# A change to a kernel

A Trainium2 kernel in raw Bass. Each change is traced through the code before it is run; then its result is given, and at the end why.

## The inputs

From the reference program:

~~~python
kernel_name = 'mk_metaformer_d1_conv_nchw256_r2_1e14a9'
~~~

The reference program's inputs, by name, type and shape:

~~~text
x: float32 [32, 128, 56, 56]
L0_conv_w: float32 [128, 128, 3, 3]
L0_conv_b: float32 [128]
L0_conv_gamma: float32 [128]
L0_conv_beta: float32 [128]
L0_ffn_attention_mask: float32 [8, 1, 1, 2048]
L0_ffn_wr: float32 [128, 1]
L0_ffn_br: float32 [1]
L0_ffn_w1: float32 [128, 512]
L0_ffn_b1: float32 [512]
L0_ffn_w2: float32 [512, 128]
L0_ffn_b2: float32 [128]
~~~

## The kernel

This version passes the check below.

~~~python
import numpy as np
import concourse.bass as bass
from concourse import mybir
from contextlib import ExitStack
C = 128
SIDE = 56
TOK = SIDE * SIDE
ROWS = 8
T = ROWS * SIDE
NCH = TOK // T
TAPS = 9
PAD = SIDE + 2
TILE = 112
NT = TOK // TILE
TPG = T // TILE
HID = 512
NB = HID // C
TOP = max(1, int(0.5 * TOK)) - 1
CAND = 16
SUB = C // CAND
SLEN = TOK // SUB
ROUNDS = 8
MR_ROWS, MR_COLS = 98, 32
EPS = 1e-5
K_ID, K_CEN, K_SAME, K_FLAG, K_STRI, K_TRIU, K_ONES, K_CIDX, K_MHALF, K_END = (
    0, 128, 256, 384, 512, 640, 672, 800, 801, 801 + NT)
def constants():
    t = np.zeros((C, K_END), np.float32)
    p, q = np.arange(C)[:, None], np.arange(C)[None, :]
    t[:, K_ID:K_ID + C] = p == q
    t[:, K_CEN:K_CEN + C] = (p == q) - 1.0 / C
    t[:, K_SAME:K_SAME + C] = p % CAND == q % CAND
    t[:, K_FLAG:K_FLAG + C] = (p >= 1) & (p < CAND)
    t[:, K_STRI:K_STRI + C] = p < q
    t[:, K_TRIU:K_TRIU + MR_COLS] = p <= q[:, :MR_COLS]
    t[:, K_ONES:K_ONES + C] = 1.0
    t[:, K_CIDX] = np.arange(C) % CAND
    t[:, K_MHALF:K_END] = -0.5
    return t
POS = 2 * NB * NCH
TRANSPOSE_AT = [0, 2, 4, 8, 10, 12, 14]
WROW_AT = 6
VAR_AT = 15
STAT_AT = 22
NORM_AT = [29, 33, 37, 41, 45, 49, 53]
OUT_AT = [3, 7, 11, 15, 19, 24, 27]
COUNT_AT = [17, 21, 26, 30, 35, 39, 44, 48]
INDEX_AT = [18, 23, 27, 32, 36, 41, 45, 50]
MASK_AT = 52
SCAN_AT = 54
RELU_AT = [12, 18, 24, 30, 36, 42, 48]
SPLIT = {1: "dve", 3: "pool"}
def block_kernel(nc, consts, x_in, cw_in, cb_in, gamma_in, beta_in, wr_in, br_in, w1_in, b1_in,
                 w2_in, b2_in, out, n_img):
    f32, f32r = mybir.dt.float32, mybir.dt.float32r
    bf16, f16, i32 = mybir.dt.bfloat16, mybir.dt.float16, mybir.dt.int32
    ALU = mybir.AluOpType
    ACT = mybir.ActivationFunctionType
    AX = mybir.AxisListType
    x_v = x_in.rearrange("b c h w -> (b c) (h w)")
    out_v = out.rearrange("b c h w -> (b c) (h w)")
    y_dram = nc.dram_tensor("y_int", [n_img * C, TOK], f16).ap()
    w_dram = nc.dram_tensor("w_row", [n_img, TOK], f32).ap()
    with ExitStack() as ctx:
        def sb(name, shape, dt):
            return ctx.enter_context(nc.sbuf_tensor(name, shape, dt))
        def sem(name):
            return ctx.enter_context(nc.semaphore(name))
        kt = sb("kt", [C, K_END], f32)
        ident = kt[:, K_ID:K_ID + C]
        centre_r = sb("centre_r", [C, C], f32r)
        ones_r = sb("ones_r", [C, C], f32r)
        cwT = sb("cwT", [C, TAPS, C], bf16)
        w1_h = sb("w1_h", [C, HID], f32r)
        w1_l = sb("w1_l", [C, HID], f32r)
        w2_f = sb("w2_f", [C, NB, C], f32)
        w2_h = sb("w2_h", [C, NB, C], f32r)
        w2_l = sb("w2_l", [C, NB, C], f32r)
        b1c = sb("b1c", [C, NB], f32)
        cols = sb("cols", [C, 8], f32)
        cb_c, gamma_c, beta_c, b2_c, wr_c, br_c = (cols[:, i:i + 1] for i in range(6))
        wsel_h = sb("wsel_h", [C, 2 * C], f32r)
        wsel_l = sb("wsel_l", [C, 2 * C], f32r)
        sm = sb("sm", [C, 32], f32)
        (wr2, bound2, bound, half, abs_sum, bn_ve, bn_r, mean_y, bias_d) = (sm[:, i:i + 1] for i in range(9))
        wmean = sm[:, 16:16 + TAPS]
        bn_mv = sm[:, 26:28]
        ident_b = sb("ident_b", [C, C], bf16)
        steps = sb("steps", [C, ROUNDS], f32)
        candc = sb("candc", [C, ROUNDS], f32)
        neg_b = sb("neg_b", [C, 1], f32)
        cand0 = sb("cand0", [C, 1], f32)
        alpha = sb("alpha", [C, 1], f32)
        bn_s = sb("bn_s", [C, 1], f32)
        bn_t = sb("bn_t", [C, 1], f32)
        xb = [sb(f"xb{b}", [C, TOK], f32) for b in range(2)]
        y16 = [sb(f"y16{b}", [C, TOK], f16) for b in range(2)]
        base = [sb(f"base{b}", [C, TOK], f32) for b in range(2)]
        yo = [sb(f"yo{b}", [C, TOK], f32) for b in range(2)]
        th = sb("th", [C, TOK], f32r)
        tl = sb("tl", [C, TOK], f32r)
        sg = [yo[b][:, 0:PAD * PAD // 2].bitcast(bf16).rearrange("p (r w) -> p r w", w=PAD) for b in range(2)]
        bnst = base[0][:, 0:n_img * NCH * 6].rearrange("p (g s) -> p g s", s=6)
        xh = [th[:, b * T:(b + 1) * T] for b in range(2)]
        xl = [tl[:, b * T:(b + 1) * T] for b in range(2)]
        zr = [sb(f"zr{b}", [C, T], f32) for b in range(2)]
        ur = [sb(f"ur{b}", [C, T], f32) for b in range(2)]
        tr = [sb(f"tr{b}", [C, T], f32) for b in range(2)]
        hs = [sb(f"hs{b}", [C, NB, T], f32) for b in range(2)]
        hh = [sb(f"hh{b}", [C, len(SPLIT), T], f32r) for b in range(2)]
        hl = [sb(f"hl{b}", [C, len(SPLIT), T], f32r) for b in range(2)]
        cw, cwc = (h[:, :, :].rearrange("p a b -> p (a b)")[:, 0:C * TAPS] for h in hs)
        cwa = base[1][:, 0:C * TAPS]
        cws = base[1][:, C * TAPS:C * TAPS * 3 // 2].bitcast(bf16).rearrange("o (t i) -> o t i", i=C)
        w1_f = base[1][:, 2 * C * TAPS:2 * C * TAPS + HID]
        rows = sb("rows", [C, TOK], f32r)
        st = sb("st", [TILE, NT, 6], f32)
        stw = sb("stw", [TILE, 6, NT], f32)
        rm = sb("rm", [TILE, 2, NT], f32)
        rms = sb("rms", [NT, 2, 2, TILE], f32r)
        wrow = sb("wrow", [NCH, T], f32)
        wse = sb("wse", [C, SLEN], f32)
        junk = sb("junk", [C, SLEN], bf16)
        wk = sb("wk", [MR_ROWS, MR_COLS], f32)
        mk = sb("mk", [MR_ROWS, 8, MR_COLS], f32)
        mks = sb("mks", [MR_ROWS, 2, MR_COLS], f32r)
        et = sb("et", [MR_COLS, MR_ROWS], f32)
        srch = sb("srch", [C, 8], f32)
        lo_c, cand_c, rowg_c, rowe_c, off_c = (srch[:, i:i + 1] for i in range(5))
        srch16 = sb("srch16", [C, 2], f16)
        cnt_c, flag_c = srch16[:, 0:1], srch16[:, 1:2]
        same_b = sb("same_b", [C, C], f16)
        flag_b = sb("flag_b", [C, C], f16)
        ps = ctx.enter_context(nc.psum_tensor("ps", [C, 8, 512], f32))
        H_BANK, Y_BANK, T_BANK, BC0, BC1 = 0, 4, 5, 6, 7
        CEN_BANK, CONV_BANK = 0, 2
        ties_sb = mk[:, 2, :]
        cnt_ps = ps[:, T_BANK, 0:1]
        idx_ps = ps[:, T_BANK, 1:2]
        off_ps = ps[0:MR_ROWS, T_BANK, T:T + 1]
        params_in = sem("params_in")
        prep = sem("prep")
        prep_pool = sem("prep_pool")
        wr2_ready = sem("wr2_ready")
        wr2_summed = sem("wr2_summed")
        bound_ready = sem("bound_ready")
        bound_rooted = sem("bound_rooted")
        cw_centred = sem("cw_centred")
        abs_summed = sem("abs_summed")
        cw_signed = sem("cw_signed")
        cw_transposed = sem("cw_transposed")
        tables_ready = sem("tables_ready")
        var_bn_ready = sem("var_bn_ready")
        bn_rooted = sem("bn_rooted")
        cw_ready = sem("cw_ready")
        border_clear = sem("border_clear")
        x_in_s = [sem(f"x_in{b}") for b in range(2)]
        xh_ready = sem("xh_ready")
        split_ready = sem("split_ready")
        centred = sem("centred")
        signed = sem("signed")
        conv_done = sem("conv_done")
        y_copied = sem("y_copied")
        bn_taken = sem("bn_taken")
        y_saved = [sem(f"y_saved{b}") for b in range(2)]
        coef_ready = sem("coef_ready")
        xy_in = [sem(f"xy_in{b}") for b in range(2)]
        relu_ready = sem("relu_ready")
        x1_ready = sem("x1_ready")
        transposed = sem("transposed")
        stats_taken = sem("stats_taken")
        stat_step = sem("stat_step")
        var_ready = sem("var_ready")
        rstd_ready = sem("rstd_ready")
        mr_ready = sem("mr_ready")
        stat_rows = sem("stat_rows")
        rms_h = sem("rms_h")
        rms_ready = sem("rms_ready")
        norm_rows_in = sem("norm_rows_in")
        bc_stats = sem("bc_stats")
        u_ready = sem("u_ready")
        t_ready = sem("t_ready")
        base_ready = sem("base_ready")
        th_ready = sem("th_ready")
        tl_ready = sem("tl_ready")
        w_done = sem("w_done")
        w_taken = sem("w_taken")
        w_saved = sem("w_saved")
        w_search_in = sem("w_search_in")
        w_mask_in = sem("w_mask_in")
        search_dve = sem("search_dve")
        search_pe = sem("search_pe")
        search_step = sem("search_step")
        mask_step = sem("mask_step")
        ties_ready = sem("ties_ready")
        ties_t = sem("ties_t")
        ties_copied = sem("ties_copied")
        ties_scanned = sem("ties_scanned")
        gate_ready = sem("gate_ready")
        gate_rows_in = sem("gate_rows_in")
        bc_gate = sem("bc_gate")
        h_done = sem("h_done")
        gelu_done = sem("gelu_done")
        hh_ready = sem("hh_ready")
        hl_ready = {e: sem(f"hl_ready_{e}") for e in set(SPLIT.values())}
        y_done = sem("y_done")
        y_taken = sem("y_taken")
        gated = sem("gated")
        out_ready = sem("out_ready")
        out_saved = [sem(f"out_saved{b}") for b in range(2)]
        def wait_count(eng, semaphore, value):
            if not (isinstance(value, int) and value <= 0):
                eng.wait_ge(semaphore, value)
        def pairs(eng, body, first, last, lo, hi):
            for n in range(lo, first):
                body(n, n % 2)
            turns = (last - first) // 2
            with eng.Fori(0, turns) as k:
                body(k * 2 + first, first % 2)
                body(k * 2 + (first + 1), (first + 1) % 2)
            for n in range(first + 2 * turns, hi):
                body(n, n % 2)
        def is_int(n):
            return isinstance(n, int)
        def has(n, low=0, high=n_img):
            return not is_int(n) or low <= n < high
        def cut(t, c, size=T):
            return t[:, c * size:(c + 1) * size]
        def low_hidden(eng, ops, n, b, c, j):
            g, s = n * NCH + c, sorted(SPLIT).index(j)
            eng.wait_ge(hh_ready, g * len(SPLIT) + s + 1)
            ops.tensor_tensor(hl[(b + c) % 2][:, s, :], hs[(b + c) % 2][:, j, :],
                              hh[(b + c) % 2][:, s, :].bitcast(f32), ALU.subtract).then_inc(hl_ready[SPLIT[j]], 1)
        P1 = (1, n_img - 1)
        P2 = (1, n_img - 3)
        block = ctx.enter_context(nc.Block())
        @block.sync
        def _(sp):
            sp.dma_start(kt[:, :], consts).then_inc(params_in, 16)
            sp.dma_start(cw, cw_in.rearrange("o i h w -> o (i h w)")).then_inc(params_in, 16)
            for n in range(2):
                sp.dma_start(xb[n][:, :], x_v[n * C:(n + 1) * C, :]).then_inc(x_in_s[n], 16)
            for i, p in enumerate((cb_in, gamma_in, beta_in, b2_in)):
                sp.dma_start(cols[:, i:i + 1], p.rearrange("(c a) -> c a", a=1)).then_inc(params_in, 16)
            sp.dma_start(wr_c, wr_in).then_inc(params_in, 16)
            sp.dma_start(br_c, br_in.rearrange("(a n) -> a n", a=1).to_broadcast([C, 1])).then_inc(params_in, 16)
            for j in range(NB):
                sp.dma_start(b1c[:, j:j + 1], b1_in[j * C:(j + 1) * C].rearrange("(c a) -> c a", a=1)
                             ).then_inc(params_in, 16)
            sp.dma_start(w1_f, w1_in).then_inc(params_in, 16)
            sp.dma_start(w2_f[:, :, :], w2_in.rearrange("(n p) d -> p n d", p=C)).then_inc(params_in, 16)
            def phase1(n, b):
                if has(n + 2):
                    sp.wait_ge(split_ready, (n + 1) * NCH)
                    sp.dma_start(xb[b][:, :], x_v[bass.ds((n + 2) * C, C), :]).then_inc(x_in_s[b], 16)
                sp.wait_ge(y_copied, (n + 1) * NCH)
                sp.dma_start(y_dram[bass.ds(n * C, C), :], y16[b][:, :]).then_inc(y_saved[b], 16)
            pairs(sp, phase1, 1, n_img - 2, 0, n_img)
            def load(n, b):
                sp.dma_start(xb[b][:, :], x_v[bass.ds(n * C, C), :]).then_inc(xy_in[b], 16)
                sp.dma_start(y16[b][:, :], y_dram[bass.ds(n * C, C), :]).then_inc(xy_in[b], 16)
            for b in range(2):
                sp.wait_ge(y_saved[b], 16 * (n_img // 2))
            sp.wait_ge(bn_taken, n_img * NCH)
            load(0, 0)
            def phase2(n, b):
                if has(n):
                    sp.wait_ge(w_taken, n + 1)
                    sp.dma_start(w_dram[bass.ds(n, 1), :].rearrange("a (c t) -> (a c) t", t=T),
                                 wrow[:, :]).then_inc(w_saved, 16)
                    sp.wait_ge(w_saved, (n + 1) * 16)
                    w_n = w_dram[bass.ds(n, 1), :]
                    sp.dma_start(wse[:, :], w_n.rearrange("a (s t) -> s a t", s=SUB).to_broadcast([SUB, CAND, SLEN])
                                 ).then_inc(w_search_in, 16)
                    sp.dma_start(wk[:, :], w_n.rearrange("a (r t) -> (a r) t", t=MR_COLS)).then_inc(w_mask_in, 16)
                if has(n + 1):
                    sp.wait_ge(rms_ready, n + 2)
                    for q in range(2):
                        for s in range(2):
                            sp.dma_start(rows[32 * q + s:32 * q + s + 1, :].bitcast(f32)
                                         .rearrange("a (j p) -> a j p", p=TILE),
                                         rms[:, s, q, :].bitcast(f32)).then_inc(norm_rows_in, 16)
                if has(n - 1):
                    sp.wait_ge(out_ready, n * NCH)
                    sp.dma_start(out_v[bass.ds((n - 1) * C, C), :], yo[1 - b][:, :]).then_inc(out_saved[1 - b], 16)
                if has(n):
                    sp.wait_ge(gate_ready, n + 1)
                    for s in range(2):
                        sp.dma_start(rows[64 + s:65 + s, :].bitcast(f32)
                                     .rearrange("a (r t) -> a r t", t=MR_COLS),
                                     mks[:, s, :].bitcast(f32)).then_inc(gate_rows_in, 16)
                if has(n + 3):
                    if has(n + 1):
                        sp.wait_ge(base_ready, (n + 2) * NCH)
                    load(n + 3, 1 - b)
            pairs(sp, phase2, 1, n_img - 3, -2, n_img + 1)
            for b in range(2):
                sp.wait_ge(out_saved[b], 16 * (n_img // 2))
        @block.gpsimd
        def _(pool):
            nc.gpsimd.memset(wsel_h[:, :].bitcast(f32), 0.0).then_inc(prep_pool, 1)
            nc.gpsimd.memset(wsel_l[:, :].bitcast(f32), 0.0).then_inc(prep_pool, 1)
            pool.wait_ge(bound_ready, 1)
            nc.gpsimd.tensor_tensor(bound, bound2, half, ALU.pow).then_inc(bound_rooted, 1)
            pool.wait_ge(var_bn_ready, 1)
            nc.gpsimd.tensor_tensor(bn_r, bn_ve, kt[:, K_MHALF:K_MHALF + 1], ALU.pow).then_inc(bn_rooted, 1)
            def residual(n, b, c):
                pool.wait_ge(relu_ready, n * NCH + c + 1)
                nc.gpsimd.tensor_tensor(cut(xb[b], c), cut(xb[b], c), zr[(b + c) % 2][:, :],
                                        ALU.add).then_inc(x1_ready, 1)
            def low_part(n, b, c):
                pool.wait_ge(th_ready, n * NCH + c + 1)
                nc.gpsimd.tensor_tensor(cut(tl, c), tr[(b + c) % 2][:, :], cut(th, c).bitcast(f32),
                                        ALU.subtract).then_inc(tl_ready, 1)
            def phase2(n, b):
                for pos in range(POS + 1):
                    slot, j = divmod(pos, 2 * NB)
                    if pos < POS and SPLIT.get(j - 1) == "pool" and has(n):
                        low_hidden(pool, nc.gpsimd, n, b, slot, j - 1)
                    if pos == VAR_AT + 1 and has(n + 1):
                        pool.wait_ge(var_ready, n + 2)
                        nc.gpsimd.tensor_tensor(rm[:, 0, :], stw[:, 5, :], kt[0:TILE, K_MHALF:K_END],
                                                ALU.pow).then_inc(rstd_ready, 1)
                    if pos in RELU_AT and has(n + 2):
                        residual(n + 2, b, RELU_AT.index(pos))
                    if pos - 1 in NORM_AT and has(n + 1):
                        c = NORM_AT.index(pos - 1)
                        if has(n):
                            pool.wait_ge(h_done, (n * NCH + c + 1) * NB)
                        low_part(n + 1, 1 - b, c)
            pairs(pool, phase2, *P2, -2, n_img + 1)
        @block.scalar
        def _(act):
            act.wait_ge(cw_centred, 1)
            nc.scalar.activation(cwa, cwc, ACT.Abs, accum_out=abs_sum).then_inc(abs_summed, 1)
            nc.scalar.activation(cws, cwc.rearrange("o (i t) -> o t i", t=TAPS),
                                 ACT.Sign).then_inc(cw_signed, 1)
            for t in range(TAPS):
                act.wait_ge(cw_transposed, t + 1)
                nc.scalar.activation(cwT[:, t, :], ps[:, t % 2, 0:C // 2].bitcast(bf16),
                                     ACT.Copy).then_inc(cw_ready, 1)
            def sign(n, b, c):
                g = n * NCH + c
                act.wait_ge(centred, g + 1)
                if c == 0:
                    if has(n - 2):
                        act.wait_ge(conv_done, (n - 1) * NCH)
                    if is_int(n) and n == 0:
                        act.wait_ge(border_clear, 2)
                bank = CEN_BANK + (b + c) % 2
                nc.scalar.activation(sg[b][:, 1 + c * ROWS:1 + (c + 1) * ROWS, 1:1 + SIDE],
                                     ps[:, bank, 0:T].rearrange("p (r w) -> p r w", w=SIDE),
                                     ACT.Sign).then_inc(signed, 1)
            for c in range(NCH):
                sign(0, 0, c)
            def phase1(n, b):
                for c in range(NCH):
                    act.wait_ge(conv_done, n * NCH + c + 1)
                    if c == 0 and has(n - 2):
                        act.wait_ge(y_saved[b], (n - b) * 8)
                        act.wait_ge(bn_taken, (n - 1) * NCH)
                    nc.scalar.activation(cut(y16[b], c), ps[:, CONV_BANK + (b + c) % 2, 0:T],
                                         ACT.Copy).then_inc(y_copied, 1)
                    if has(n + 1):
                        sign(n + 1, 1 - b, c)
            pairs(act, phase1, 3, n_img - 1, 0, n_img)
            act.wait_ge(coef_ready, 2)
            def phase2(n, b):
                for pos in range(POS + 1):
                    slot, j = divmod(pos, 2 * NB)
                    if pos < POS and j < NB and has(n):
                        g = n * NCH + slot
                        act.wait_ge(h_done, g * NB + j + 1)
                        if j == 0:
                            wait_count(act, y_done, g - 1)
                        nc.scalar.activation(hs[(b + slot) % 2][:, j, :], ps[:, H_BANK + j, 0:T],
                                             ACT.Gelu_apprx_tanh, bias=b1c[:, j:j + 1]).then_inc(gelu_done, 1)
                        if j in SPLIT:
                            nc.scalar.activation(hh[(b + slot) % 2][:, sorted(SPLIT).index(j), :],
                                                 ps[:, H_BANK + j, 0:T], ACT.Gelu_apprx_tanh,
                                                 bias=b1c[:, j:j + 1]).then_inc(hh_ready, 1)
                    if j == 2 * NB - 1 and (has(n) and slot > 0 or slot == 0 and has(n - 1)):
                        c = (slot - 1) % NCH
                        m, mb = (n, b) if slot > 0 else (n - 1, 1 - b)
                        act.wait_ge(y_done, m * NCH + c + 1)
                        if c == 0 and has(m - 2):
                            act.wait_ge(out_saved[mb], (m - mb) * 8)
                        nc.scalar.activation(cut(yo[mb], c), ps[:, Y_BANK, 0:T], ACT.Identity,
                                             bias=b2_c).then_inc(y_taken, 1)
                    if pos in RELU_AT and has(n + 2):
                        c = RELU_AT.index(pos)
                        g = (n + 2) * NCH + c
                        if c == 0:
                            act.wait_ge(xy_in[b], (n + 2 - b) * 16 + 32)
                        wait_count(act, x1_ready, g - 1)
                        nc.scalar.activation(zr[(b + c) % 2][:, :], cut(y16[b], c), ACT.Relu,
                                             bias=bn_t[:, :], scale=bn_s[:, :]).then_inc(relu_ready, 1)
                    if pos - 1 in NORM_AT and has(n + 1):
                        c = NORM_AT.index(pos - 1)
                        if has(n):
                            act.wait_ge(h_done, (n * NCH + c + 1) * NB)
                        act.wait_ge(t_ready, (n + 1) * NCH + c + 1)
                        nc.scalar.activation(cut(th, c), tr[(1 - b + c) % 2][:, :],
                                             ACT.Copy).then_inc(th_ready, 1)
            pairs(act, phase2, 3, n_img - 3, -2, n_img + 1)
        @block.vector
        def _(dve):
            done = [0]
            def link(ins):
                done[0] += 1
                ins.then_inc(prep, 1)
                dve.wait_ge(prep, done[0])
            V = nc.vector
            for b in range(2):
                V.memset(sg[b], 0.0).then_inc(border_clear, 1)
            dve.wait_ge(params_in, 16 * N_PARAMS)
            V.tensor_copy(centre_r[:, :], kt[:, K_CEN:K_CEN + C]).then_inc(tables_ready, 1)
            def split(n, b, c):
                g = n * NCH + c
                if c == 0:
                    dve.wait_ge(x_in_s[b], (n - b) * 8 + 16)
                wait_count(dve, centred, g - 1)
                V.tensor_copy(xh[(b + c) % 2][:, :], cut(xb[b], c)).then_inc(xh_ready, 1)
            def split_low(n, b, c):
                dve.wait_ge(xh_ready, n * NCH + c + 1)
                V.tensor_tensor(xl[(b + c) % 2][:, :], cut(xb[b], c), xh[(b + c) % 2][:, :].bitcast(f32),
                                ALU.subtract).then_inc(split_ready, 1)
            link(V.tensor_reduce(wmean, cw.rearrange("o (i t) -> o t i", t=TAPS), AX.X, ALU.add))
            link(V.tensor_scalar(wmean, wmean, 1.0 / C, None, ALU.mult))
            cw3 = cw.rearrange("o (i t) -> o i t", t=TAPS)
            cwc3 = cwc.rearrange("o (i t) -> o i t", t=TAPS)
            for t in range(TAPS):
                last = V.tensor_scalar(cwc3[:, :, t], cw3[:, :, t], wmean[:, t:t + 1], -1.0, ALU.subtract, ALU.max)
            link(last)
            V.tensor_scalar(cwc, cwc, 1.0, None, ALU.min).then_inc(cw_centred, 1)
            V.tensor_copy(ident_b[:, :], ident).then_inc(tables_ready, 1)
            V.tensor_tensor(wr2, wr_c, wr_c, ALU.mult).then_inc(wr2_ready, 1)
            V.memset(half, 0.5)
            V.tensor_copy(same_b[:, :], kt[:, K_SAME:K_SAME + C])
            V.tensor_copy(flag_b[:, :], kt[:, K_FLAG:K_FLAG + C])
            V.tensor_copy(w1_h[:, :], w1_f)
            V.tensor_copy(w2_h[:, :, :], w2_f[:, :, :])
            V.tensor_copy(ones_r[:, :], kt[:, K_ONES:K_ONES + C])
            dve.wait_ge(prep_pool, 2)
            link(V.tensor_copy(wsel_h[:, C:C + 1], wr_c))
            V.tensor_tensor(w1_l[:, :], w1_f, w1_h[:, :].bitcast(f32), ALU.subtract)
            V.tensor_tensor(w2_l[:, :, :], w2_f[:, :, :], w2_h[:, :, :].bitcast(f32), ALU.subtract)
            link(V.tensor_tensor(wsel_l[:, C:C + 1], wr_c, wsel_h[:, C:C + 1].bitcast(f32), ALU.subtract))
            dve.wait_ge(wr2_summed, 1)
            V.tensor_scalar(bound2, ps[:, BC0, 0:1], float(C), 1e-30, ALU.mult, ALU.add).then_inc(bound_ready, 1)
            link(V.scalar_tensor_tensor(lo_c, br_c, -1.0, br_c, ALU.mult, ALU.max))
            dve.wait_ge(bound_rooted, 1)
            link(V.tensor_tensor(bound, bound, lo_c, ALU.add))
            link(V.tensor_scalar(bound.bitcast(i32), bound.bitcast(i32), 0x7F800000, None, ALU.bitwise_and))
            link(V.tensor_scalar(neg_b[:, :], bound, -2.0, None, ALU.mult))
            for r in range(ROUNDS):
                last = V.tensor_scalar(steps[:, r:r + 1], neg_b[:, :], -2.0 / CAND ** (r + 1), None, ALU.mult)
            link(last)
            link(V.tensor_scalar(candc[:, :], steps[:, :], kt[:, K_CIDX:K_CIDX + 1], None, ALU.mult))
            link(V.tensor_tensor(cand0[:, :], neg_b[:, :], candc[:, 0:1], ALU.add))
            for c in range(NCH):
                split(0, 0, c)
                split_low(0, 0, c)
            def batch_stats(n, b, c):
                g = n * NCH + c
                dve.wait_ge(y_copied, g + 1)
                V.bn_stats(bnst[:, bass.ds(g, 1), :], cut(y16[b], c)).then_inc(bn_taken, 1)
            def phase1(n, b):
                for c in range(NCH):
                    if has(n + 1):
                        split(n + 1, 1 - b, c)
                        split_low(n + 1, 1 - b, c)
                    if c:
                        batch_stats(n, b, c - 1)
                    elif has(n - 1):
                        batch_stats(n - 1, 1 - b, NCH - 1)
            pairs(dve, phase1, *P1, 0, n_img)
            batch_stats(n_img - 1, (n_img - 1) % 2, NCH - 1)
            dve.wait_ge(bn_taken, n_img * NCH)
            link(V.bn_aggr(bn_mv, bnst[:, :, :]))
            dve.wait_ge(abs_summed, 1)
            link(V.tensor_scalar(alpha[:, :], abs_sum, 1.0 / (C * TAPS), None, ALU.mult))
            link(V.scalar_tensor_tensor(mean_y, bn_mv[:, 0:1], alpha[:, :], cb_c, ALU.mult, ALU.add))
            link(V.tensor_scalar(bn_ve, bn_mv[:, 1:2], alpha[:, :], alpha[:, :], ALU.mult, ALU.mult))
            V.tensor_scalar(bn_ve, bn_ve, EPS, None, ALU.add).then_inc(var_bn_ready, 1)
            link(V.tensor_tensor(bias_d, cb_c, mean_y, ALU.subtract))
            dve.wait_ge(bn_rooted, 1)
            link(V.tensor_tensor(bn_r, bn_r, gamma_c, ALU.mult))
            V.tensor_tensor(bn_s[:, :], bn_r, alpha[:, :], ALU.mult).then_inc(coef_ready, 1)
            V.scalar_tensor_tensor(bn_t[:, :], bias_d, bn_r, beta_c, ALU.mult, ALU.add).then_inc(coef_ready, 1)
            def tile_stats(m, c):
                dve.wait_ge(transposed, m * NCH + c + 1)
                for i in range(TPG):
                    last = V.bn_stats(st[:, c * TPG + i, :], ps[0:TILE, T_BANK, i * C:(i + 1) * C])
                last.then_inc(stats_taken, 1)
            STAT_STEPS = 5
            mean2, dif, m2sum, sq, var_c, ve_c = (stw[:, i, :] for i in range(6))
            def link_stat(ins, m, j):
                ins.then_inc(stat_step, 1)
                dve.wait_ge(stat_step, m * STAT_STEPS + j)
            def token_variance(m):
                dve.wait_ge(stats_taken, (m + 1) * NCH)
                V.tensor_tensor(mean2, st[:, :, 1], st[:, :, 4], ALU.add)
                link_stat(V.tensor_tensor(dif, st[:, :, 1], st[:, :, 4], ALU.subtract), m, 1)
                V.tensor_tensor(m2sum, st[:, :, 2], st[:, :, 5], ALU.add)
                link_stat(V.tensor_tensor(sq, dif, dif, ALU.mult), m, 2)
                link_stat(V.scalar_tensor_tensor(var_c, sq, C / 4.0, m2sum, ALU.mult, ALU.add), m, 3)
                V.tensor_scalar(ve_c, var_c, 1.0 / C, EPS, ALU.mult, ALU.add).then_inc(var_ready, 1)
            def mean_over_std(m):
                dve.wait_ge(rstd_ready, m + 1)
                V.scalar_tensor_tensor(rm[:, 1, :], mean2, 0.5, rm[:, 0, :], ALU.mult, ALU.mult).then_inc(mr_ready, 1)
            def split_stats(m):
                dve.wait_ge(stat_rows, m + 1)
                src = ps[0:NT, T_BANK, 0:2 * C].rearrange("j (q p) -> j q p", q=2)[:, :, 0:TILE]
                link_stat(V.tensor_copy(rms[:, 0, :, :], src), m, 4)
                V.tensor_tensor(rms[:, 1, :, :], src, rms[:, 0, :, :].bitcast(f32),
                                ALU.subtract).then_inc(rms_ready, 1)
                V.tensor_copy(stw[0:1, 3, 0:1], stw[0:1, 2, 0:1]).then_inc(stat_step, 1)
            def scale_tokens(m, b, c):
                g = m * NCH + c
                ring = (b + c) % 2
                dve.wait_ge(bc_stats, 2 * g + 1)
                V.tensor_tensor(ur[ring][:, :], cut(xb[b], c), ps[:, BC0, 0:T], ALU.mult).then_inc(u_ready, 1)
            def centre_tokens(m, b, c):
                g = m * NCH + c
                ring = (b + c) % 2
                dve.wait_ge(bc_stats, 2 * g + 2)
                dve.wait_ge(u_ready, g + 1)
                wait_count(dve, th_ready, g - 1)
                wait_count(dve, tl_ready, g - 1)
                V.tensor_tensor(tr[ring][:, :], ur[ring][:, :], ps[:, BC1, 0:T], ALU.subtract).then_inc(t_ready, 1)
            def token_base(m, b, c):
                g = m * NCH + c
                ring = (b + c) % 2
                dve.wait_ge(t_ready, g + 1)
                V.tensor_tensor(cut(base[b], c), cut(xb[b], c), tr[ring][:, :], ALU.add).then_inc(base_ready, 1)
            def take_router(n):
                dve.wait_ge(w_done, n + 1)
                if has(n - 1):
                    dve.wait_ge(w_saved, n * 16)
                V.tensor_scalar(wrow[:, :], ps[0:NCH, T_BANK, 0:T], br_c[0:NCH, :], None,
                                ALU.add).then_inc(w_taken, 1)
            SEARCH_STEPS = 2 * ROUNDS - 1
            def count_above(n, r):
                if r == 0:
                    dve.wait_ge(w_search_in, (n + 1) * 16)
                else:
                    dve.wait_ge(search_step, n * SEARCH_STEPS + 2 * r)
                with nc.allow_low_precision(reason="integers up to SLEN"):
                    V.tensor_scalar(junk[:, :], wse[:, :], cand0[:, :] if r == 0 else cand_c, None, ALU.is_ge,
                                    ALU.add, accum_out=cnt_c).then_inc(search_dve, 1)
            def flag_candidates(n, r):
                dve.wait_ge(search_pe, n * 2 * ROUNDS + 2 * r + 1)
                V.tensor_scalar(flag_c, cnt_ps, float(TOP), None, ALU.is_ge).then_inc(search_dve, 1)
            def narrow(n, r):
                dve.wait_ge(search_pe, n * 2 * ROUNDS + 2 * r + 2)
                V.scalar_tensor_tensor(lo_c, idx_ps, steps[:, r:r + 1], neg_b[:, :] if r == 0 else lo_c,
                                       ALU.mult, ALU.add).then_inc(search_step, 1)
                dve.wait_ge(search_step, n * SEARCH_STEPS + 2 * r + 1)
                if r + 1 < ROUNDS:
                    V.tensor_tensor(cand_c, lo_c, candc[:, r + 1:r + 2], ALU.add).then_inc(search_step, 1)
            above, at_least, ties, keep, chosen, gate = (mk[:, i, :] for i in range(6))
            R = slice(0, MR_ROWS)
            MASK_STEPS = 7
            def link_mask(ins, n, j):
                ins.then_inc(mask_step, 1)
                dve.wait_ge(mask_step, n * MASK_STEPS + j)
            def find_ties(n):
                dve.wait_ge(w_mask_in, (n + 1) * 16)
                V.tensor_scalar(at_least, wk[:, :], lo_c[R, :], 0.0, ALU.subtract, ALU.is_ge)
                link_mask(V.tensor_scalar(above, wk[:, :], lo_c[R, :], steps[R, ROUNDS - 1:ROUNDS],
                                          ALU.subtract, ALU.is_ge), n, 1)
                link_mask(V.tensor_tensor(ties, at_least, above, ALU.subtract), n, 2)
                V.tensor_reduce(rowg_c[R, :], above, AX.X, ALU.add)
                V.tensor_reduce(rowe_c[R, :], ties, AX.X, ALU.add).then_inc(ties_ready, 1)
            def copy_ties(n):
                dve.wait_ge(ties_t, n + 1)
                V.tensor_copy(et[:, :], ps[0:MR_COLS, T_BANK, 0:MR_ROWS])
                V.tensor_copy(off_c[R, :], off_ps).then_inc(ties_copied, 1)
            def gates(n):
                dve.wait_ge(ties_scanned, n + 1)
                dve.wait_ge(ties_copied, n + 1)
                link_mask(V.tensor_scalar(keep, ps[R, T_BANK, C:C + MR_COLS], off_c[R, :], float(TOP),
                                          ALU.add, ALU.is_le), n, 3)
                link_mask(V.tensor_tensor(keep, keep, ties, ALU.mult), n, 4)
                link_mask(V.tensor_tensor(chosen, above, keep, ALU.add), n, 5)
                link_mask(V.tensor_tensor(gate, chosen, wk[:, :], ALU.mult), n, 6)
                link_mask(V.tensor_copy(mks[:, 0, :], gate), n, 7)
                V.tensor_tensor(mks[:, 1, :], gate, mks[:, 0, :].bitcast(f32), ALU.subtract).then_inc(gate_ready, 1)
            def apply_gate(m, b, c):
                g = m * NCH + c
                dve.wait_ge(bc_gate, g + 1)
                dve.wait_ge(y_taken, g + 1)
                V.tensor_tensor(cut(yo[b], c), cut(yo[b], c), ps[:, BC1, 0:T], ALU.mult).then_inc(gated, 1)
            def add_base(m, b, c):
                g = m * NCH + c
                dve.wait_ge(gated, g + 1)
                dve.wait_ge(base_ready, g + 1)
                V.tensor_tensor(cut(yo[b], c), cut(yo[b], c), cut(base[b], c), ALU.add).then_inc(out_ready, 1)
            def phase2(n, b):
                for pos in range(POS):
                    slot, j = divmod(pos, 2 * NB)
                    if SPLIT.get(j - 1) == "dve" and has(n):
                        low_hidden(dve, V, n, b, slot, j - 1)
                    if pos == WROW_AT + 1 and has(n):
                        take_router(n)
                    if pos in COUNT_AT and has(n):
                        flag_candidates(n, COUNT_AT.index(pos))
                    if pos in INDEX_AT and has(n):
                        r = INDEX_AT.index(pos)
                        narrow(n, r)
                        if r + 1 < ROUNDS:
                            count_above(n, r + 1)
                    if pos == COUNT_AT[0] - 1 and has(n):
                        count_above(n, 0)
                    if pos == INDEX_AT[-1] and has(n):
                        find_ties(n)
                    if pos == MASK_AT and has(n):
                        copy_ties(n)
                    if pos == SCAN_AT and has(n):
                        gates(n)
                    if pos in TRANSPOSE_AT and has(n + 1):
                        tile_stats(n + 1, TRANSPOSE_AT.index(pos))
                    if pos == VAR_AT and has(n + 1):
                        token_variance(n + 1)
                    if pos == STAT_AT - 1 and has(n + 1):
                        mean_over_std(n + 1)
                    if pos == STAT_AT and has(n + 1):
                        split_stats(n + 1)
                    if pos in OUT_AT and has(n - 1):
                        apply_gate(n - 1, 1 - b, OUT_AT.index(pos))
                    if pos - 1 in OUT_AT and has(n - 1):
                        add_base(n - 1, 1 - b, OUT_AT.index(pos - 1))
                    if pos in NORM_AT and has(n + 1):
                        scale_tokens(n + 1, 1 - b, NORM_AT.index(pos))
                    if pos - 1 in NORM_AT and has(n + 1):
                        centre_tokens(n + 1, 1 - b, NORM_AT.index(pos - 1))
                    if pos - 2 in NORM_AT and has(n + 1):
                        token_base(n + 1, 1 - b, NORM_AT.index(pos - 2))
            pairs(dve, phase2, *P2, -1, n_img + 1)
        @block.tensor
        def _(pe):
            M = nc.tensor.matmul
            pe.wait_ge(wr2_ready, 1)
            M(ps[:, BC0, 0:1], kt[:, K_ONES:K_ONES + C], wr2, start=True, stop=True).then_inc(wr2_summed, 1)
            pe.wait_ge(tables_ready, 2)
            pe.wait_ge(cw_signed, 1)
            for t in range(TAPS):
                wait_count(pe, cw_ready, t - 1)
                nc.tensor.transpose(ps[:, t % 2, 0:C // 2].bitcast(bf16), cws[:, t, :],
                                    ident_b[:, :]).then_inc(cw_transposed, 1)
            pe.wait_ge(cw_ready, TAPS)
            def centre(n, b, c):
                g = n * NCH + c
                pe.wait_ge(split_ready, g + 1)
                wait_count(pe, signed, g - 1)
                bank = ps[:, CEN_BANK + (b + c) % 2, 0:T]
                M(bank, centre_r[:, :], xh[(b + c) % 2][:, :], start=True, stop=False)
                M(bank, centre_r[:, :], xl[(b + c) % 2][:, :], start=False, stop=True).then_inc(centred, 1)
            def conv(n, b, c):
                g = n * NCH + c
                pe.wait_ge(signed, n * NCH + min(c + 2, NCH))
                wait_count(pe, y_copied, g - 1)
                bank = ps[:, CONV_BANK + (b + c) % 2, 0:T].rearrange("p (r w) -> p r w", w=SIDE)
                for t in range(TAPS):
                    dy, dx = divmod(t, 3)
                    last = M(bank, cwT[:, t, :], sg[b][:, c * ROWS + dy:c * ROWS + dy + ROWS, dx:dx + SIDE],
                             start=t == 0, stop=t == TAPS - 1)
                last.then_inc(conv_done, 1)
            for c in range(NCH):
                centre(0, 0, c)
            def phase1(n, b):
                for c in range(NCH):
                    conv(n, b, c)
                    if has(n + 1):
                        centre(n + 1, 1 - b, c)
            pairs(pe, phase1, *P1, 0, n_img)
            pe.wait_ge(y_copied, n_img * NCH)
            pe.wait_ge(bn_taken, n_img * NCH)
            def transposes(m, b, c, n):
                pe.wait_ge(x1_ready, m * NCH + c + 1)
                if c == 0:
                    if has(n - 1):
                        pe.wait_ge(gate_ready, n)
                else:
                    pe.wait_ge(stats_taken, m * NCH + c)
                if c and TRANSPOSE_AT[c - 1] < WROW_AT < TRANSPOSE_AT[c] and has(n):
                    pe.wait_ge(w_taken, n + 1)
                for i in range(TPG):
                    lo = c * T + i * TILE
                    last = nc.tensor.transpose(ps[0:TILE, T_BANK, i * C:(i + 1) * C], xb[b][:, lo:lo + TILE], ident)
                last.then_inc(transposed, 1)
            def router(n, b):
                pe.wait_ge(tl_ready, (n + 1) * NCH)
                if has(n + 1):
                    done = sum(p < WROW_AT for p in TRANSPOSE_AT)
                    pe.wait_ge(stats_taken, (n + 1) * NCH + done)
                bank = ps[:, T_BANK, 0:T]
                for c in range(NCH):
                    for i, (w, t) in enumerate(((wsel_h, th), (wsel_h, tl), (wsel_l, th))):
                        last = M(bank, w[:, C - c:2 * C - c], cut(t, c), start=c == 0 and i == 0,
                                 stop=c == NCH - 1 and i == 2)
                last.then_inc(w_done, 1)
            def rows_of_stats(m, n):
                pe.wait_ge(mr_ready, m + 1)
                if has(n):
                    done = sum(p <= STAT_AT for p in COUNT_AT) + sum(p < STAT_AT for p in INDEX_AT)
                    pe.wait_ge(search_dve, n * 2 * ROUNDS + done + 1)
                for q in range(2):
                    last = nc.tensor.transpose(ps[0:NT, T_BANK, q * C:q * C + TILE], rm[:, q, :],
                                               ident[0:TILE, 0:TILE])
                last.then_inc(stat_rows, 1)
            def spread_stats(m, b, c, n, pos):
                g = m * NCH + c
                if c == 0:
                    pe.wait_ge(norm_rows_in, (m + 1) * 64)
                wait_count(pe, u_ready, g)
                M(ps[:, BC0, 0:T], ones_r[0:2, :], cut(rows[0:2, :], c), start=True, stop=True).then_inc(bc_stats, 1)
                wait_count(pe, t_ready, g)
                if has(n - 1):
                    pe.wait_ge(gated, (n - 1) * NCH + sum(p <= pos for p in OUT_AT))
                M(ps[:, BC1, 0:T], ones_r[32:34, :], cut(rows[32:34, :], c), start=True, stop=True).then_inc(bc_stats, 1)
            def spread_gates(m, b, c, n, pos):
                g = m * NCH + c
                if c == 0:
                    pe.wait_ge(gate_rows_in, (m + 1) * 32)
                if c:
                    pe.wait_ge(gated, g)
                if has(n + 1):
                    pe.wait_ge(t_ready, (n + 1) * NCH + sum(p < pos for p in NORM_AT))
                else:
                    pe.wait_ge(t_ready, (n if has(n) else n_img) * NCH + (NCH if has(n) else 0))
                M(ps[:, BC1, 0:T], ones_r[64:66, :], cut(rows[64:66, :], c), start=True, stop=True).then_inc(bc_gate, 1)
            def hidden(n, b, c, j):
                g = n * NCH + c
                if j == 0:
                    pe.wait_ge(tl_ready, g + 1)
                if j in SPLIT:
                    wait_count(pe, hh_ready, (g - 1) * len(SPLIT) + sorted(SPLIT).index(j) + 1)
                else:
                    wait_count(pe, gelu_done, (g - 1) * NB + j + 1)
                bank = ps[:, H_BANK + j, 0:T]
                blk = slice(j * C, (j + 1) * C)
                M(bank, w1_h[:, blk], cut(th, c), start=True, stop=False)
                M(bank, w1_h[:, blk], cut(tl, c), start=False, stop=False)
                M(bank, w1_l[:, blk], cut(th, c), start=False, stop=True).then_inc(h_done, 1)
            def output(n, b, c, j):
                g = n * NCH + c
                if j == 0:
                    wait_count(pe, y_taken, g)
                first, final = j == 0, j == NB - 1
                bank = ps[:, Y_BANK, 0:T]
                if j in SPLIT:
                    i = sorted(SPLIT).index(j)
                    same = [q for q in sorted(SPLIT) if SPLIT[q] == SPLIT[j]]
                    pe.wait_ge(hl_ready[SPLIT[j]], g * len(same) + same.index(j) + 1)
                    high, low = hh[(b + c) % 2][:, i, :], hl[(b + c) % 2][:, i, :]
                    pe.wait_ge(hh_ready, g * len(SPLIT) + i + 1)
                    M(bank, w2_h[:, j, :], high, start=first, stop=False)
                    M(bank, w2_h[:, j, :], low, start=False, stop=False)
                    last = M(bank, w2_l[:, j, :], high, start=False, stop=final)
                else:
                    pe.wait_ge(gelu_done, g * NB + j + 1)
                    last = M(bank, w2_f[:, j, :], hs[(b + c) % 2][:, j, :], start=first, stop=final)
                if j == NB - 1:
                    last.then_inc(y_done, 1)
            def count_candidates(n, r):
                pe.wait_ge(search_dve, n * 2 * ROUNDS + 2 * r + 1)
                if r == 0 and has(n + 1):
                    pe.wait_ge(stats_taken, (n + 2) * NCH)
                M(cnt_ps, same_b[:, :], cnt_c, start=True, stop=True).then_inc(search_pe, 1)
            def choose_candidate(n, r):
                pe.wait_ge(search_dve, n * 2 * ROUNDS + 2 * r + 2)
                if r == sum(p < STAT_AT for p in INDEX_AT) and has(n + 1):
                    pe.wait_ge(rms_ready, n + 2)
                M(idx_ps, flag_b[:, :], flag_c, start=True, stop=True).then_inc(search_pe, 1)
            def transpose_ties(n):
                pe.wait_ge(ties_ready, n + 1)
                R = slice(0, MR_ROWS)
                nc.tensor.transpose(ps[0:MR_COLS, T_BANK, 0:MR_ROWS], ties_sb, ident[R, R])
                M(off_ps, kt[R, K_ONES:K_ONES + MR_ROWS], rowg_c[R, :], start=True, stop=False)
                M(off_ps, kt[R, K_STRI:K_STRI + MR_ROWS], rowe_c[R, :], start=False, stop=True).then_inc(ties_t, 1)
            def scan_ties(n):
                pe.wait_ge(ties_copied, n + 1)
                M(ps[0:MR_ROWS, T_BANK, C:C + MR_COLS], et[:, :], kt[0:MR_COLS, K_TRIU:K_TRIU + MR_COLS],
                  start=True, stop=True).then_inc(ties_scanned, 1)
            def phase2(n, b):
                for pos in range(POS):
                    c, j = divmod(pos, 2 * NB)
                    if j < NB and has(n):
                        hidden(n, b, c, j)
                    if j >= NB and c > 0 and has(n):
                        output(n, b, c - 1, j - NB)
                    if j >= NB and c == 0 and has(n - 1):
                        output(n - 1, 1 - b, NCH - 1, j - NB)
                    if pos in TRANSPOSE_AT and has(n + 1):
                        transposes(n + 1, 1 - b, TRANSPOSE_AT.index(pos), n)
                    if pos == WROW_AT and has(n):
                        router(n, b)
                    if pos in COUNT_AT and has(n):
                        count_candidates(n, COUNT_AT.index(pos))
                    if pos in INDEX_AT and has(n):
                        choose_candidate(n, INDEX_AT.index(pos))
                    if pos == MASK_AT and has(n):
                        transpose_ties(n)
                    if pos == SCAN_AT and has(n):
                        scan_ties(n)
                    if pos == STAT_AT and has(n + 1):
                        rows_of_stats(n + 1, n)
                    if pos in OUT_AT and has(n - 1):
                        spread_gates(n - 1, 1 - b, OUT_AT.index(pos), n, pos)
                    if pos in NORM_AT and has(n + 1):
                        spread_stats(n + 1, 1 - b, NORM_AT.index(pos), n, pos)
            pairs(pe, phase2, *P2, -1, n_img + 1)
N_PARAMS = 14
_INS = ["x", "L0_conv_w", "L0_conv_b", "L0_conv_gamma", "L0_conv_beta", "L0_ffn_wr", "L0_ffn_br",
        "L0_ffn_w1", "L0_ffn_b1", "L0_ffn_w2", "L0_ffn_b2"]
def kernel(**inputs):
    import concourse.bacc as _bacc
    from concourse.bass_utils import run_bass_kernel_spmd as _run
    nc = _bacc.Bacc("TRN2", target_bir_lowering=False, num_devices=1)
    arrays = {"consts": constants()}
    for name in _INS:
        arrays[name] = np.ascontiguousarray(inputs[name])
    args = [nc.dram_tensor(name, a.shape, mybir.dt.from_np(a.dtype), kind="ExternalInput").ap()
            for name, a in arrays.items()]
    shape = arrays["x"].shape
    args.append(nc.dram_tensor("result", shape, mybir.dt.float32, kind="ExternalOutput").ap())
    block_kernel(nc, *args, shape[0])
    r = _run(nc, [arrays], core_ids=[0])
    return r.results[0]["result"]
~~~

## The check

Each version is built for the chip and then run in the instruction-level simulator with its race detector on. The run must end, and the outputs must be finite and agree with the reference within bounds. A version can fail by a data race, a semaphore race, a deadlock, NaN or inf, wrong values, a read of memory that it has not written, or a refusal by the build. The simulator fills memory that was never written with NaN and refuses most reads of bytes that still belong to an earlier tile.

## Change 1, to the kernel above

~~~diff
--- before.py
+++ after.py
@@ -38,16 +38,16 @@
     t[:, K_MHALF:K_END] = -0.5
     return t
 POS = 2 * NB * NCH
-TRANSPOSE_AT = [0, 2, 4, 8, 10, 12, 14]
-WROW_AT = 6
+TRANSPOSE_AT = [0, 2, 6, 8, 10, 12, 14]
+WROW_AT = 4
 VAR_AT = 15
 STAT_AT = 22
 NORM_AT = [29, 33, 37, 41, 45, 49, 53]
-OUT_AT = [3, 7, 11, 15, 19, 24, 27]
-COUNT_AT = [17, 21, 26, 30, 35, 39, 44, 48]
-INDEX_AT = [18, 23, 27, 32, 36, 41, 45, 50]
-MASK_AT = 52
-SCAN_AT = 54
+OUT_AT = [5, 8, 11, 15, 19, 24, 27]
+COUNT_AT = [15, 21, 25, 29, 34, 38, 42, 47]
+INDEX_AT = [17, 23, 27, 31, 36, 40, 44, 49]
+MASK_AT = 53
+SCAN_AT = 55
 RELU_AT = [12, 18, 24, 30, 36, 42, 48]
 SPLIT = {1: "dve", 3: "pool"}
 def block_kernel(nc, consts, x_in, cw_in, cb_in, gamma_in, beta_in, wr_in, br_in, w1_in, b1_in,
@@ -231,6 +231,7 @@
             eng.wait_ge(hh_ready, g * len(SPLIT) + s + 1)
             ops.tensor_tensor(hl[(b + c) % 2][:, s, :], hs[(b + c) % 2][:, j, :],
                               hh[(b + c) % 2][:, s, :].bitcast(f32), ALU.subtract).then_inc(hl_ready[SPLIT[j]], 1)
+        MASK_STEPS = 7
         P1 = (1, n_img - 1)
         P2 = (1, n_img - 3)
         block = ctx.enter_context(nc.Block())
@@ -491,7 +492,7 @@
             def tile_stats(m, c):
                 dve.wait_ge(transposed, m * NCH + c + 1)
                 for i in range(TPG):
-                    last = V.bn_stats(st[:, c * TPG + i, :], ps[0:TILE, T_BANK, i * C:(i + 1) * C])
+                    last = V.bn_stats(st[:, c * TPG + i, :], ps[0:TILE, T_BANK if c % 2 else BC0, i * C:(i + 1) * C])
                 last.then_inc(stats_taken, 1)
             STAT_STEPS = 5
             mean2, dif, m2sum, sq, var_c, ve_c = (stw[:, i, :] for i in range(6))
@@ -561,7 +562,6 @@
                     V.tensor_tensor(cand_c, lo_c, candc[:, r + 1:r + 2], ALU.add).then_inc(search_step, 1)
             above, at_least, ties, keep, chosen, gate = (mk[:, i, :] for i in range(6))
             R = slice(0, MR_ROWS)
-            MASK_STEPS = 7
             def link_mask(ins, n, j):
                 ins.then_inc(mask_step, 1)
                 dve.wait_ge(mask_step, n * MASK_STEPS + j)
@@ -600,8 +600,6 @@
             def phase2(n, b):
                 for pos in range(POS):
                     slot, j = divmod(pos, 2 * NB)
-                    if SPLIT.get(j - 1) == "dve" and has(n):
-                        low_hidden(dve, V, n, b, slot, j - 1)
                     if pos == WROW_AT + 1 and has(n):
                         take_router(n)
                     if pos in COUNT_AT and has(n):
@@ -619,6 +617,8 @@
                         copy_ties(n)
                     if pos == SCAN_AT and has(n):
                         gates(n)
+                    if SPLIT.get(j - 1) == "dve" and has(n):
+                        low_hidden(dve, V, n, b, slot, j - 1)
                     if pos in TRANSPOSE_AT and has(n + 1):
                         tile_stats(n + 1, TRANSPOSE_AT.index(pos))
                     if pos == VAR_AT and has(n + 1):
@@ -679,16 +679,17 @@
             pe.wait_ge(bn_taken, n_img * NCH)
             def transposes(m, b, c, n):
                 pe.wait_ge(x1_ready, m * NCH + c + 1)
-                if c == 0:
-                    if has(n - 1):
-                        pe.wait_ge(gate_ready, n)
-                else:
-                    pe.wait_ge(stats_taken, m * NCH + c)
-                if c and TRANSPOSE_AT[c - 1] < WROW_AT < TRANSPOSE_AT[c] and has(n):
+                if c == 0 and has(n):
+                    pe.wait_ge(u_ready, (n + 1) * NCH)
+                if c == 1 and has(n - 1):
+                    pe.wait_ge(mask_step, (n - 1) * MASK_STEPS + 3)
+                if c > 1:
+                    pe.wait_ge(stats_taken, m * NCH + c - 1)
+                if c > 1 and TRANSPOSE_AT[c - 2] < WROW_AT < TRANSPOSE_AT[c] and has(n):
                     pe.wait_ge(w_taken, n + 1)
                 for i in range(TPG):
                     lo = c * T + i * TILE
-                    last = nc.tensor.transpose(ps[0:TILE, T_BANK, i * C:(i + 1) * C], xb[b][:, lo:lo + TILE], ident)
+                    last = nc.tensor.transpose(ps[0:TILE, T_BANK if c % 2 else BC0, i * C:(i + 1) * C], xb[b][:, lo:lo + TILE], ident)
                 last.then_inc(transposed, 1)
             def router(n, b):
                 pe.wait_ge(tl_ready, (n + 1) * NCH)
~~~

### Trace

1. The diff, in order.
 - Schedule: `TRANSPOSE_AT[2]` 4→6, `WROW_AT` 6→4, `OUT_AT` starts 5, 8; `COUNT_AT`/`INDEX_AT` shifted, `MASK_AT` 52→53, `SCAN_AT` 54→55.
 - `MASK_STEPS` moves to the enclosing scope.
 - `tile_stats` reads BC0 (bank 6) for even c and T_BANK (bank 5) for odd c.
 - DVE `low_hidden` moves below the search and mask calls.
 - `transposes` gets new waits (`u_ready`, `mask_step`, `stats_taken` with a lag of one chunk, `w_taken`) and alternates banks. The `gate_ready` wait goes.

2. Search order. Merged, COUNT and INDEX run 15,17,21,23,25,27,29,31,34,36,38,40,42,44,47,49, strictly alternating. `count_above(n,0)` is at 14, `find_ties` at 49. `rows_of_stats` at 22 computes done = 2 (15, 21) + 1 (17) = 3 and waits for `search_dve` n*16+4, which is flag 1, issued by DVE at position 21. The next search write, `choose_candidate` r=1 at 23, matches `r == sum(p < STAT_AT ...)` = 1 and waits for `rms_ready` n+2. The chain holds.

3. Can the first count deadlock? `count_candidates` r=0 at 15 waits for `stats_taken` (n+2)*7. The last `tile_stats`, c=6, is at DVE position 14, ahead of `flag_candidates` at 15. No cycle forms. The wait also covers every read of bank 5 by odd chunks.

4. Even chunks in BC0. c=0 at position 0 waits for `u_ready` (n+1)*7, so all seven `scale_tokens` reads of BC0 for image n have finished. For n=-1 the only earlier reader is the `bound2` instruction, long before the `bn_taken` wait on PE. c=2 waits for `stats_taken` m*7+1 (chunk 0 read), c=4 for +3, c=6 for +5; each covers the previous even chunk. After c=6, `spread_stats` c=0 waits for `norm_rows_in`, behind `rms_ready`, behind all the statistics. Four blocks of 128 columns fill 512, which is one bank.

5. Odd chunks in T_BANK. c=1 at position 2 waits for `mask_step` (n-1)*7+3. Step 3 of `gates` is `link_mask(V.tensor_scalar(keep, ps[R, T_BANK, C:C + MR_COLS], ...), n, 3)`, the last PSUM read of the mask for image n-1. So the wait is exact. For n=0 the earlier T_BANK reader is `split_stats` of image 0, covered through `norm_rows_in` before the PE's `spread_stats`. c=3 waits for +2 and also for `w_taken`, since 2 < 4 < 8. c=5 waits for +4, covering chunk 3.

6. Router at position 4 when image n+1 exists: done counts positions 0 and 2, so `stats_taken` (n+1)*7+2 covers chunk 1 in T_BANK. The mask read is ordered too, since c=1 came earlier on PE behind `mask_step`. `take_router` at DVE position 5 precedes any later wait on it. This case closes.

7. `low_hidden` on DVE runs at positions 2, 10, 18, 26, 34, 42, 50. At 34 and 42 a flag now precedes it. PE's count at 34 does not need slot 4's `hl`, which is first needed at PE position 45. No cycle. `MASK_STEPS` is an integer visible to both closures.

8. `spread_gates` at 5: `gate_rows_in` n*32, `t_ready` (n+1)*7 + 0, so bank 7 is free of image n's `centre_tokens`. `apply_gate` at DVE 5 follows `take_router`. At position 29 the `gated` count includes all seven. Closed.

9. Router for the last image, n = n_img-1. `has(n + 1)` is false, so `transposes` is not called at all, and the `stats_taken` wait in `router` is skipped. What remains is `pe.wait_ge(tl_ready, (n + 1) * NCH)`. Does that order the bank-5 read of `gates(n_img-2)`? `tl_ready` for the last chunk comes from `low_part`, behind `th_ready`, behind `t_ready` from `centre_tokens` at `pos - 1 in NORM_AT`, i.e. DVE position 54. Before the change `SCAN_AT` was 54 and `gates` stood above `centre_tokens` in that position, with its own `link_mask` waits, so `t_ready` implied that the read was over. Now `gates` is at 55, after `centre_tokens`. The implication is gone.

10. Other waits on PE between `scan_ties(n_img-2)` at 55 and this router, tested one by one.
 - Output at 55, j=3: `hl_ready` from pool, and `hh_ready`.
 - Hidden at 0–4 of the last trip: `tl_ready`, `gelu_done` and `hh_ready`, all from pool or ACT.
 - ACT's inputs there are `h_done`, `y_done` and, at 54, `t_ready`; none needs position 55 of DVE.
 - Output at 4, j=0: `y_taken` for chunk 5 and `gelu_done`; chunk 5's DVE `hl` was made at position 42.
 - `spread_gates` waits for `gate_rows_in`, which does follow `gates`, but it is at position 5, after the router.
 None of them closes the gap.

11. Overlap: the router's accumulating matmuls write `ps[:, T_BANK, 0:T]`, 128 partitions by columns 0–447 of bank 5. The `keep` instruction reads partitions 0–97, columns 128–159 of bank 5. The same words, written by PE and read by DVE, have no ordering chain. The Trainium skill's PSUM page states that engines are not arbitrated on a bank and that such accesses need semaphore guards. The tail trip is unrolled with integer n, so `has` is evaluated really and the wait is really missing.

12. Weighing: the loop's middle trips, the new BC0 transposes and the search order are all guarded. The one fault is the last image's router against the previous image's `keep` read, unordered on every schedule. A race detector working on ordering should report it; were the read to win in time, the values would still be right. The forecast is a data race on bank 5.

Verdict before the run: it fails with a data race (chance of passing: 8 in 100).

### Result

The version failed with a data race.

~~~text
PsumBankConflict: PSUM bank conflict (core 0): PE WRITE(ps) and the earlier DVE READ(ps) both use PSUM bank 5, partitions 0-31, and nothing orders them: the earlier instruction is DVE instruction #4637 and engine PE is only synchronized with DVE instructions through #4636.
Prior Instruction I-4447 : DVE TensorScalarPtr wait:S[ties_copied]>=31 out=[dt.float32@mk_set+96:[[256, 98], [1, 32]]] in=[dt.float32@ps_set+2688:[[4096, 98], [1, 32]], dt.float32@srch_set+4:[[8, 98], [1, 1]], 1567] op0=AluOpType.add reverse0=False op1=AluOpType.is_le reverse1=False apply_transpose=False is_tensor_scalar_addr=False is_scalar_tensor_tensor=False is_tensor_tensor_scan=False negate_second_output=False  update:S[mask_step]++1
Current Instruction I-7519 :  PE Matmult wait:S[tl_ready]>=224 out=[dt.float32@ps_set+2560:[[4096, 128], [1, 448]]] in=[dt.float32r@th_set:[[3136, 128], [1, 448]], dt.float32r@wsel_h_set+128:[[256, 128], [1, 128]]] start_tensor_calc=True stop_tensor_calc=False tile_size=(128, 128) tile_position=(0, 0) 
~~~

## Trying a fix

Step 9 found it. `ties_copied` >= 31 marks `gates(30)`; `tl_ready` >= 224, or 32 × 7, marks `router(31)`. `SCAN_AT` = 55 set it off. That router needs its own `mask_step` wait; elsewhere, chunk 1 of `transposes` supplies it, so the new schedule can stay.

~~~diff
--- before.py
+++ after.py
@@ -697,4 +697,6 @@
                     done = sum(p < WROW_AT for p in TRANSPOSE_AT)
                     pe.wait_ge(stats_taken, (n + 1) * NCH + done)
+                elif has(n - 1):
+                    pe.wait_ge(mask_step, (n - 1) * MASK_STEPS + 3)
                 bank = ps[:, T_BANK, 0:T]
                 for c in range(NCH):
~~~

For image 31 the wait is for 30 × 7 + 3 = 213, the increment of the `keep` instruction itself, so the router's write follows that read. DVE reaches it after `scan_ties(30)`, which PE issued in the previous trip, so no cycle forms. Later `mask_step` increments follow the counted ones through `link_mask`, so the semaphore stays sound. The remaining risk is a second fault in the last two trips that the first one hid. Chance of passing: 90 in 100.

The patched version passed the check.

The patched version passed, so the race on bank 5 is gone and no second fault showed; it was not run on a chip. The patch cures the fault with the `keep` read's own count and keeps the new schedule. It gives up only starting the last router before that read. "`SCAN_AT` = 55 set it off" names half: `OUT_AT[0]` 5 behind `WROW_AT` 4 removed the other protection. Moving `SCAN_AT` back to 54 is another place, not run.

## Why change 1 failed

The deciding rule is the Trainium skill's, from its PSUM page: two engines that use one bank and quadrant need an ordering between them, because the hardware does not arbitrate.

The kernel before the change was protected twice. `SCAN_AT` 54 put `gates` ahead of `centre_tokens` in the same position. `OUT_AT[0]` 3 came before `WROW_AT` 6, so `spread_gates` had already waited for `gate_rows_in`, behind `gate_ready`.

On a chip, an overlap in time raises an error or returns wrong data. Whether these two accesses overlap there was not run.

The trace in hindsight. The forecast was right. Step 9 decided it, and step 11 holds as well: the `tl_ready` wait left on the matmul reaches back only to `centre_tokens` at 54.

Step 10 is false in "Hidden at 0–4 of the last trip": `if j < NB` limits hidden calls in slot 0 to positions 0–3. It also lists "Output at 55, j=3" as standing between `scan_ties` and the router, but `phase2` calls `output` before `scan_ties` at 55. Neither slip touches the conclusion.

Step 9 omits the old second protection, the `gate_rows_in` wait at position 3. The patched version's pass agrees with steps 2 to 8, which closed the BC0 and search doubts, in the simulator.

To carry over. When a schedule table moves a PSUM read or its bank's next writer, re-derive the ordering for the unrolled last trip, where `has(n + 1)` drops waits, including orderings that came only from position order on another engine.
